# A change to a kernel

A Trainium2 kernel in Tile. Each change is traced through the code before it is run; then its result is given, and at the end why.

## The inputs

The reference program's inputs, by name, type and shape:

~~~text
L0_attn_hidden_states: float32 [8, 2048, 256]
L0_attn_W_in: float32 [256, 1288]
L0_attn_conv_w: float32 [768, 4]
L0_attn_conv_b: float32 [768]
L0_attn_dt_bias: float32 [8]
L0_attn_A_log: float32 [8]
L0_attn_D: float32 [8]
L0_attn_norm_w: float32 [512]
L0_attn_W_out: float32 [512, 256]
L0_ffn_gate_w: float32 [256, 8]
L0_ffn_gate_b: float32 [8]
L0_ffn_expert_w: float32 [8, 256, 256]
L0_ffn_expert_b: float32 [8, 256]
L0_c: float32 [8, 256]
L0_wmod: float32 [256, 1536]
~~~

## The kernel

This version passes the check below.

~~~python
import heapq
from contextlib import ExitStack
import concourse.bass as bass
import concourse.tile as tile
from concourse import mybir
from concourse.bass import ts
from concourse.masks import make_identity, make_upper_triangular
from concourse._compat import with_exitstack
F32 = mybir.dt.float32
AF = mybir.ActivationFunctionType
ALU = mybir.AluOpType
AX = mybir.AxisListType
P = 128
D_STATE = 128
D_CONV = 4
HEADDIM = 64
THRESHOLD = 0.1
EPS = 1e-5
GATE_MIN = 0.25
@with_exitstack
def kernel_body(
    ctx: ExitStack,
    tc: tile.TileContext,
    x: bass.AP,
    w_in: bass.AP,
    conv_w: bass.AP,
    conv_b: bass.AP,
    dt_bias: bass.AP,
    a_log: bass.AP,
    d_skip: bass.AP,
    norm_w: bass.AP,
    w_out: bass.AP,
    gate_w: bass.AP,
    gate_b: bass.AP,
    expert_w: bass.AP,
    expert_b: bass.AP,
    cond: bass.AP,
    wmod: bass.AP,
    out: bass.AP,
):
    nc = tc.nc
    B, L, DM = x.shape
    NPROJ = w_in.shape[1]
    DI = w_out.shape[0]
    NH = dt_bias.shape[0]
    NE = gate_w.shape[1]
    CD = conv_w.shape[0]
    KD = DM // P
    MI = DI // P
    MC = CD // P
    MB, MCC = MI, MI + 1
    T = 512
    NC = T // P
    NSB = L // T
    HALO = D_CONV - 1
    QD = P // NC
    assert NH <= QD and NH == 2 * MI and D_STATE == P and L % T == 0 and DI == NH * HEADDIM and DI <= 512 and CD == DI + 2 * P
    n_names = [0]
    def new(pool, shape, tag, bufs=None):
        n_names[0] += 1
        kw = {} if bufs is None else {"bufs": bufs}
        return pool.tile(shape, F32, tag=tag, name=f"{tag}_{n_names[0]}", **kw)
    const = ctx.enter_context(tc.tile_pool(name="const", bufs=1))
    psum = ctx.enter_context(tc.tile_pool(name="psum", bufs=1, space=bass.MemoryType.PSUM))
    N_BANKS = 8
    MOST = {"ex": 3, "pj": 2, "y": 2, "m": 4}
    ident = new(const, [P, P], "ident")
    make_identity(nc, ident)
    masks = new(const, [P, 2, P], "masks")
    ones, upper = masks[:, 0, :], masks[:, 1, :]
    nc.gpsimd.memset(ones, 1.0)
    make_upper_triangular(nc, upper, val=1.0, diag=True)
    neg_half = new(const, [P, NC], "neg_half")
    nc.gpsimd.memset(neg_half, -0.5)
    io = ctx.enter_context(tc.tile_pool(name="io", bufs=5))
    pb = ctx.enter_context(tc.tile_pool(name="per_batch", bufs=2))
    blk = ctx.enter_context(tc.tile_pool(name="block", bufs=2))
    chk = ctx.enter_context(tc.tile_pool(name="chunk", bufs=2))
    sml = ctx.enter_context(tc.tile_pool(name="small", bufs=2))
    dram = ctx.enter_context(tc.tile_pool(name="dram", bufs=2, space=bass.MemoryType.DRAM))
    order = [(b, s) for b in range(B) for s in range(NSB)]
    def load(b, s):
        xt = new(io, [P, NC, DM], "xt")
        nc.sync.dma_start(out=xt, in_=x[b, ts(s, T), :].rearrange("(c p) d -> p c d", p=P))
        return xt
    def columns(dst, src, first, count):
        nc.sync.dma_start(
            out=dst, in_=src[:, first : first + count].rearrange("(k p) n -> p k n", p=P)
        )
    cond_sb = new(sml, [B, DM], "cond_sb", bufs=1)
    nc.scalar.dma_start(out=cond_sb, in_=cond)
    nc.scalar.activation(cond_sb, cond_sb, AF.Silu)
    wpp = [new(blk, [P, KD, T], "ht1") for _ in range(2)]
    w_in_sb = new(const, [P, KD, NPROJ], "w_in_sb")
    wgate = new(const, [P, KD, 2, DM], "wgate")
    wo_n = new(const, [P, MI, DM], "wo_n")
    we_sb = new(const, [P, KD, NE, DM], "we_sb")
    conv_w_sb = new(const, [P, MC, D_CONV], "conv_w_sb")
    conv_b_sb = new(const, [P, MC], "conv_b_sb")
    norm_sb = new(const, [P, MI], "norm_sb")
    gate_w_sb = new(const, [P, KD, QD], "gate_w_sb")
    nc.gpsimd.memset(gate_w_sb, 0.0)
    d_ch = new(const, [P, MI], "d_ch")
    eb_sb = new(const, [P, NC, DM], "eb_sb")
    nc.gpsimd.memset(eb_sb, 0.0)
    heads = {name: new(const, [P, 1], name) for name in ("dt_bias", "a_log")}
    for t in heads.values():
        nc.gpsimd.memset(t, 0.0)
    heads["gate_b"] = new(const, [P, NE], "gate_b")
    w_dt = new(const, [P, KD, QD], "w_dt")
    nc.gpsimd.memset(w_dt, 0.0)
    a_neg = new(const, [P, 1], "a_neg")
    first_x = new(io, [P, NC, DM], "xt")
    for c in range(NC):
        nc.sync.dma_start(out=first_x[:, c, :], in_=x[0, ts(c, P), :])
    columns(wpp[0], wmod, 0, 2 * DM)
    columns(w_in_sb[:, :, DI:], w_in, DI, NPROJ - DI)
    with nc.allow_non_contiguous_dma(reason="small vectors, an element or a few per partition"):
        nc.sync.dma_start(out=conv_w_sb, in_=conv_w.rearrange("(m p) k -> p m k", p=P))
        nc.sync.dma_start(out=conv_b_sb, in_=conv_b.rearrange("(m p) -> p m", p=P))
        columns(w_in_sb[:, :, :DI], w_in, 0, DI)
        for name, v in (("dt_bias", dt_bias), ("a_log", a_log)):
            for c in range(NC):
                nc.sync.dma_start(
                    out=heads[name][c * QD : c * QD + NH, :], in_=v.unsqueeze(1)
                )
        for q in range(2):
            nc.sync.dma_start(
                out=d_ch[ts(q, HEADDIM), :],
                in_=d_skip.rearrange("(m q) -> q m", q=2)[q].partition_broadcast(HEADDIM),
            )
        second_x = load(*order[1])
        nc.sync.dma_start(out=norm_sb, in_=norm_w.rearrange("(m p) -> p m", p=P))
        nc.sync.dma_start(out=wo_n, in_=w_out.rearrange("(m p) o -> p m o", p=P))
        for g, part in enumerate((2, 5)):
            columns(wgate[:, :, g, :], wmod, part * DM, DM)
        columns(wpp[1], wmod, 3 * DM, 2 * DM)
        nc.sync.dma_start(
            out=gate_w_sb[:, :, :NE], in_=gate_w.rearrange("(k p) e -> p k e", p=P)
        )
    nc.sync.dma_start(out=heads["gate_b"], in_=gate_b.partition_broadcast(P))
    def expert_weights():
        for c in range(NC):
            nc.sync.dma_start(out=eb_sb[c * QD : c * QD + NE, c, :], in_=expert_b)
        for e in range(NE):
            nc.sync.dma_start(
                out=we_sb[:, :, e, :], in_=expert_w[e].rearrange("(k p) o -> p k o", p=P)
            )
            yield 2.0
    def head_weights():
        nc.gpsimd.tensor_copy(w_dt[:, :, :NH], w_in_sb[:, :, DI + CD : NPROJ])
        nc.scalar.activation(a_neg, heads["a_log"], AF.Exp)
        nc.gpsimd.tensor_scalar(a_neg, a_neg, -1.0, None, ALU.mult)
        yield
    events, clock, n_events = [], [0.0], [0]
    def at(time, stage):
        heapq.heappush(events, (time, n_events[0], stage))
        n_events[0] += 1
    def after(delay, stage):
        at(clock[0] + delay, stage)
    def run():
        while events:
            clock[0], _, stage = heapq.heappop(events)
            delay = next(stage, None)
            if delay is not None:
                after(delay, stage)
    free_at, holder = [-1e9 + i for i in range(N_BANKS)], [None] * N_BANKS
    bank_of = {}
    def take(use, count=1):
        while True:
            now = clock[0]
            idle = sorted((t, i) for i, t in enumerate(free_at) if t <= now)
            held = sum(h == use and t > now for h, t in zip(holder, free_at))
            if len(idle) >= count and held + count <= MOST[use]:
                break
            yield 0.2
        got = []
        for _, i in idle[:count]:
            free_at[i], holder[i] = 1e9, use
            got.append(new(psum, [P, 512], f"bank{i}"))
            bank_of[got[-1].tensor.name] = i
        return got[0] if count == 1 else got
    def give(ps):
        free_at[bank_of.pop(ps.tensor.name)] = clock[0] + READ_TIME
    def until(d, *steps):
        while any(step not in d for step in steps):
            yield 0.2
    info = [{} for _ in order]
    gated, carry = {}, {}
    def per_head(t):
        return t.unsqueeze(2).to_broadcast([P, NH, HEADDIM])
    def by_head(t):
        return t.rearrange("p (h d) -> p h d", d=HEADDIM)
    def over(t):
        return t.unsqueeze(2).to_broadcast([P, NC, NE])
    def fetch(n):
        info[n]["x"] = (first_x, second_x)[n] if n < 2 else load(*order[n])
        yield
    mod_pp = new(const, [P, 4, KD, B], "mod_pp")
    ct = new(const, [P, KD, B], "ct")
    def condition():
        for k in range(KD):
            ps = yield from take("m")
            nc.tensor.transpose(ps[:, :B], cond_sb[:, ts(k, P)], ident[:B, :B])
            nc.scalar.copy(ct[:, k, :], ps[:, :B])
            give(ps)
        yield from modulation(0, 30.0)
    def warm():
        ps = yield from take("m")
        yield 40.9
        for _ in range(WARM):
            nc.tensor.matmul(ps[:, :P], ones, upper, start=True, stop=True)
        give(ps)
    def modulation(half, later=1.0):
        ps = yield from take("m")
        for n in range(2):
            for d in range(KD):
                for k in range(KD):
                    nc.tensor.matmul(
                        ps[:, ts(n * KD + d, B)], wpp[half][:, k, n * DM + d * P :][:, :P],
                        ct[:, k, :], start=(k == 0), stop=(k == KD - 1),
                    )
        yield later
        for n in range(2):
            nc.vector.tensor_scalar(
                mod_pp[:, 2 * half + n], ps[:, ts(n, KD * B)].rearrange("p (d b) -> p d b", b=B),
                float(n), None, ALU.add,
            )
        give(ps)
    def output_weights():
        for m in range(MI):
            nc.gpsimd.tensor_scalar(
                wo_n[:, m, :], wo_n[:, m, :], norm_sb[:, m : m + 1], None, ALU.mult
            )
        yield
    def batch_gates(b):
        rows = new(pb, [P, KD, P], "rows", bufs=1)
        nc.vector.tensor_copy(rows, ct[:, :, b : b + 1].to_broadcast([P, KD, P]))
        yield 1.0
        ps = yield from take("m")
        for k in range(KD):
            nc.tensor.matmul(
                ps, rows[:, k, :], wgate[:, k].rearrange("p g n -> p (g n)"),
                start=(k == 0), stop=(k == KD - 1),
            )
        yield 2.5
        sign = new(pb, [P, 2 * DM], "sign", bufs=1)
        gates = new(pb, [P, 2, DM], "gates")
        gf = gates.rearrange("p g n -> p (g n)")
        nc.vector.tensor_scalar(sign, ps, 0.0, 2.0, ALU.is_ge, ALU.mult)
        nc.vector.tensor_scalar(gf, ps, -1.0, None, ALU.mult)
        nc.vector.scalar_tensor_tensor(gf, ps, GATE_MIN, gf, ALU.max, ALU.max)
        nc.vector.scalar_tensor_tensor(gf, sign, -1.0, gf, ALU.add, ALU.mult)
        give(ps)
        yield 3.0
        wo = new(pb, [P, MI, DM], "wo")
        nc.gpsimd.tensor_mul(wo, wo_n, gates[:, 0:1, :].to_broadcast([P, MI, DM]))
        gated[b] = wo, gates[:, 1:2, :]
    def inv_sqrt(res, src, scale):
        n = res.shape[1]
        nc.gpsimd.tensor_scalar(res, src, scale, EPS, ALU.mult, ALU.add)
        nc.gpsimd.tensor_tensor(res, res, neg_half[:, :n], ALU.pow)
    def statistics(src, mv, c):
        stats = new(sml, [P, 6], "stats")
        nc.vector.bn_stats(stats, src[:, c, :])
        nc.vector.bn_aggr(mv[:, c, :], stats)
    def modulated(src, mv, b, half, keep):
        rstd = new(sml, [P, NC], "rstd")
        inv_sqrt(rstd, mv[:, :, 1], 1.0)
        yield 3.0
        shift = new(sml, [P, NC], "shift")
        nc.vector.scalar_tensor_tensor(shift, mv[:, :, 0], -1.0, rstd, ALU.mult, ALU.mult)
        yield 1.5
        xn = new(blk, [P, NC, DM], "xn", bufs=1)
        for c in range(NC):
            nc.scalar.activation(
                xn[:, c, :], src[:, c, :], AF.Identity,
                bias=shift[:, c : c + 1], scale=rstd[:, c : c + 1],
            )
            yield 0.6
        yield 6.0
        ht = new(blk, [P, KD, T], f"ht{half}", bufs=1 + half)
        for d in range(KD):
            ps = yield from take("m")
            for c in range(NC):
                nc.tensor.transpose(ps[:, ts(c, P)], xn[:, c, ts(d, P)], ident)
            yield 1.0
            nc.scalar.activation(
                ht[:, d, :], ps, AF.Identity,
                bias=mod_pp[:, 2 * half, d, b : b + 1],
                scale=mod_pp[:, 2 * half + 1, d, b : b + 1],
            )
            give(ps)
            yield 0.8
        yield 1.0
        keep["ht", half] = ht
    def first_norm(n):
        b, s = order[n]
        d = info[n]
        yield from until(d, "x")
        mv = new(sml, [P, NC, 2], "mv0")
        for c in range(NC):
            statistics(d["x"], mv, c)
            yield 0.6
        yield from modulated(d["x"], mv, b, 0, d)
    def conv(n, m, ps):
        acc = info[n]["xbc"][:, m, :]
        nc.scalar.activation(
            acc, ps, AF.Identity,
            bias=conv_b_sb[:, m : m + 1], scale=conv_w_sb[:, m, HALO : HALO + 1],
        )
        nc.scalar.copy(info[n]["halo"][:, m, :], ps[:, T - HALO :])
        yield 1.1
        for k in range(HALO):
            ahead = HALO - k
            nc.vector.scalar_tensor_tensor(
                acc[:, ahead:], ps[:, : T - ahead], conv_w_sb[:, m, k : k + 1], acc[:, ahead:],
                ALU.mult, ALU.add,
            )
            if k == HALO - 1:
                give(ps)
                info[n]["conv", m] = True
            yield 0.75
    def conv_ahead(n):
        if order[n][1] == 0:
            return
        halo = info[n - 1]["halo"]
        def taps(k):
            return conv_w_sb[:, :, k : k + 1].to_broadcast([P, MC, HALO - k])
        fix = info[n]["fix"] = new(blk, [P, MC, HALO], "fix")
        nc.gpsimd.tensor_mul(fix, halo, taps(0))
        for k in range(1, HALO):
            part = new(sml, [P, MC, HALO], "fix_part")[:, :, : HALO - k]
            nc.gpsimd.tensor_mul(part, halo[:, :, k:], taps(k))
            nc.gpsimd.tensor_add(fix[:, :, : HALO - k], fix[:, :, : HALO - k], part)
            yield 0.8
        info[n]["fixed"] = True
    def project_xbc(n):
        d = info[n]
        yield from until(d, ("ht", 0))
        ht = d["ht", 0]
        after(5.0, conv_ahead(n))
        d["halo"] = new(blk, [P, MC, HALO], "halo")
        d["xbc"] = new(blk, [P, MC, T], "xbc")
        for m in range(MC):
            ps = yield from take("pj")
            for k in range(KD):
                nc.tensor.matmul(
                    ps, w_in_sb[:, k, DI + m * P : DI + (m + 1) * P], ht[:, k, :],
                    start=(k == 0), stop=(k == KD - 1),
                )
            after(2.0, conv(n, m, ps))
            if m == 0:
                after(1.9, steps_of_time(n))
            yield XBC_STEP
    def silu_xbc(n):
        d = info[n]
        yield from until(d, *(("conv", m) for m in range(MC)))
        xbc = d["xbc"]
        if order[n][1] > 0:
            yield from until(d, "fixed")
            nc.vector.tensor_add(xbc[:, :, :HALO], xbc[:, :, :HALO], info[n]["fix"])
            yield 0.4
        for m in range(0, MC, 2):
            nc.scalar.activation(xbc[:, m : m + 2, :], xbc[:, m : m + 2, :], AF.Silu)
            yield 2.0
        d["xbc_silu"] = True
    def silu_z(n, m, ps):
        nc.scalar.activation(info[n]["zs"][:, m, :], ps, AF.Silu)
        info[n]["z_silu", m] = True
        give(ps)
        yield
    def project_z(n):
        d = info[n]
        yield from until(d, "xbc")
        ht = d["ht", 0]
        d["zs"] = new(blk, [P, MI, T], "zs")
        for m in range(MI):
            ps = yield from take("pj")
            for k in range(KD):
                nc.tensor.matmul(
                    ps, w_in_sb[:, k, ts(m, P)], ht[:, k, :],
                    start=(k == 0), stop=(k == KD - 1),
                )
            after(2.2, silu_z(n, m, ps))
            yield Z_STEP
    def steps_of_time(n):
        d = info[n]
        ht = d["ht", 0]
        dt_ps = yield from take("m")
        for k in range(KD):
            for c in range(NC):
                nc.tensor.matmul(
                    dt_ps[ts(c, QD), :P], w_dt[:, k, :], ht[:, k, ts(c, P)],
                    start=(k == 0), stop=(k == KD - 1), skip_group_check=True,
                )
        yield 1.0
        dtv = new(sml, [P, P], "dtv", bufs=1)
        e = new(sml, [P, P], "sp_e", bufs=1)
        u = new(sml, [P, P], "sp_u", bufs=1)
        ln = new(sml, [P, P], "sp_l", bufs=1)
        dt = new(sml, [P, P], "dt", bufs=1)
        nc.vector.tensor_scalar(dtv, dt_ps[:, :P], heads["dt_bias"], None, ALU.add)
        give(dt_ps)
        nc.vector.scalar_tensor_tensor(e, dtv, -1.0, dtv, ALU.mult, ALU.min)
        yield 0.6
        nc.scalar.activation(e, e, AF.Exp)
        yield 0.5
        nc.vector.tensor_scalar(u, e, 1.0, None, ALU.add)
        yield 0.3
        nc.scalar.activation(ln, u, AF.Ln)
        yield 1.8
        nc.vector.scalar_tensor_tensor(u, u, 1.0, e, ALU.subtract, ALU.subtract)
        nc.vector.scalar_tensor_tensor(dt, dtv, 0.0, ln, ALU.max, ALU.add)
        nc.vector.tensor_sub(dt, dt, u)
        cs = new(sml, [P, P], "cs", bufs=1)
        nc.vector.tensor_scalar(u, dt, a_neg, None, ALU.mult)
        nc.vector.tensor_tensor_scan(cs, ones, u, 0.0, ALU.mult, ALU.add)
        yield 4.0
        d["cs_d"] = new(dram, [P, P], "cs_d")
        nc.sync.dma_start(out=d["cs_d"], in_=cs)
        nc.scalar.activation(e, cs, AF.Exp, bias=cs[:, P - 1 : P], scale=-1.0)
        yield 7.0
        t_ps = yield from take("m")
        for i, t in enumerate((dt, cs, e)):
            nc.tensor.transpose(t_ps[:, ts(i, P)], t, ident)
        yield 1.0
        tok_major = d["tok"] = new(sml, [P, 3, NC, NH], "tok_major", bufs=3)
        turned = t_ps[:, : 3 * P].rearrange("p (n c q) -> p n c q", n=3, q=QD)
        nc.vector.tensor_copy(tok_major, turned[:, :, :, :NH])
        give(t_ps)
    def spread(n, c):
        yield from until(info[n], "cs_d")
        wide = info[n]["wide", c] = new(chk, [P, NH, P], "wide")
        nc.sync.dma_start(
            out=wide, in_=info[n]["cs_d"][c * QD : c * QD + NH, :].partition_broadcast(P)
        )
        yield
    def within(n, c):
        d = info[n]
        yield from until(d, "tok", ("wide", c))
        xbc, tok_major, wide = d["xbc"], d["tok"], d["wide", c]
        tok = ts(c, P)
        bt, ct_ = xbc[:, MB, tok], xbc[:, MCC, tok]
        w = new(chk, [P, NH, P], "w", bufs=3)
        for h in range(NH):
            nc.scalar.activation(
                w[:, h, :], wide[:, h, :], AF.Relu, bias=tok_major[:, 1, c, h : h + 1], scale=-1.0
            )
            if h % 4 == 3:
                yield 1.6
        yield from until(d, "xbc_silu")
        x_ps, b_ps = yield from take("m", 2)
        for m in range(MI):
            nc.tensor.transpose(x_ps[:, ts(m, P)], xbc[:, m, tok], ident)
        nc.tensor.transpose(b_ps[:, :P], bt, ident)
        nc.tensor.matmul(b_ps[:, P : 2 * P], bt, ct_, start=True, stop=True)
        nc.scalar.activation(wide, wide, AF.Exp)
        nc.scalar.activation(w, w, AF.Exp, scale=-1.0)
        yield 1.2
        xdt = new(chk, [P, DI], "xdt", bufs=3)
        nc.vector.tensor_tensor(
            by_head(xdt), by_head(x_ps[:, :DI]), per_head(tok_major[:, 0, c, :]), ALU.mult
        )
        both = new(chk, [P, 2, P], "both")
        nc.vector.tensor_mul(both, b_ps[:, : 2 * P].rearrange("p (n i) -> p n i", n=2), masks)
        bm, sm = both[:, 0, :], both[:, 1, :]
        give(x_ps)
        give(b_ps)
        last = s_of(n) == NSB - 1 and c == NC - 1
        yield 1.0
        if not last:
            xdec = new(chk, [P, DI], "xdec", bufs=1)
            nc.gpsimd.tensor_tensor(
                by_head(xdec), by_head(xdt), per_head(tok_major[:, 2, c, :]), ALU.mult
            )
        yield 0.6
        nc.vector.tensor_tensor(w, w, sm[:, None, :].to_broadcast([P, NH, P]), ALU.mult)
        yield 1.8
        cw = new(chk, [P, NH, P], "cw", bufs=3)
        nc.gpsimd.tensor_tensor(cw, wide, ct_[:, None, :].to_broadcast([P, NH, P]), ALU.mult)
        yield 2.0
        if c > 0:
            yield from until(d, ("state", c - 1))
        elif s_of(n) > 0:
            yield from until(info[n - 1], ("state", NC - 1))
        yield 3.5
        state = carry.get("state") if (s_of(n), c) != (0, 0) else None
        if not last:
            st_ps = yield from take("m")
            nc.tensor.matmul(st_ps[:, :DI], bm, xdec, start=True, stop=True)
            behind = new(blk, [P, DI], "state", bufs=4)
            if state is not None:
                nc.gpsimd.tensor_tensor(
                    by_head(behind), by_head(state), per_head(wide[:, :, P - 1]), ALU.mult
                )
            carry["state"] = behind
        d["state", c] = True
        d["parts", c] = [(xdt, w)] if state is None else [(xdt, w), (state, cw)]
        yield 1.5
        if not last:
            if state is None:
                nc.vector.tensor_copy(behind, st_ps[:, :DI])
            else:
                nc.vector.tensor_add(behind, st_ps[:, :DI], behind)
            give(st_ps)
        if c % 2:
            yield 1.5
            yield from outputs(n, c - 1)
    def outputs(n, first):
        d = info[n]
        xbc, g = d["xbc"], d["zs"]
        pair = yield from take("y", 2)
        for j, y_ps in enumerate(pair):
            parts = d["parts", first + j]
            for i, (lhs, rhs) in enumerate(parts):
                for h in range(NH):
                    m, q = divmod(h, 2)
                    nc.tensor.matmul(
                        y_ps[ts(q, HEADDIM), ts(m, P)], lhs[:, ts(h, HEADDIM)], rhs[:, h, :],
                        start=(i == 0 and m == 0), stop=(i == len(parts) - 1),
                        skip_group_check=True,
                    )
        yield from until(d, *(("z_silu", m) for m in range(MI)))
        for j, y_ps in enumerate(pair):
            c = first + j
            tok = ts(c, P)
            yield 1.4
            y = y_ps.rearrange("p (m t) -> p m t", m=MI)
            for m in range(MI):
                nc.vector.scalar_tensor_tensor(
                    y[:, m, :], xbc[:, m, tok], d_ch[:, m : m + 1], y[:, m, :],
                    ALU.mult, ALU.add,
                )
            nc.vector.tensor_tensor(g[:, :, tok], y, g[:, :, tok], ALU.mult)
            give(y_ps)
            yield 1.8
            if c == 0:
                d["sqs"] = new(sml, [P, NC, P], "sqs", bufs=1)
            sq = new(chk, [P, MI, P], "sq", bufs=1)
            nc.scalar.activation(sq, g[:, :, tok], AF.Square)
            yield 0.8
            nc.gpsimd.tensor_add(sq[:, 0:2, :], sq[:, 0:2, :], sq[:, 2:4, :])
            nc.gpsimd.tensor_add(d["sqs"][:, c, :], sq[:, 0, :], sq[:, 1, :])
            d["y", c] = True
    def s_of(n):
        return order[n][1]
    def output(n):
        b, s = order[n]
        d = info[n]
        yield from until(d, *(("y", c) for c in range(NC)))
        wo = gated[b][0]
        yield 5.0
        s_ps = yield from take("m")
        for c in range(NC):
            nc.tensor.transpose(s_ps[:, ts(c, P)], d["sqs"][:, c, :], ident)
        yield 1.2
        ms = new(sml, [P, NC], "ms")
        nc.vector.tensor_reduce(ms, s_ps.rearrange("p (c t) -> p c t", c=NC), AX.X, ALU.add)
        give(s_ps)
        yield 0.9
        rs = new(sml, [P, NC], "rs")
        inv_sqrt(rs, ms, 1.0 / DI)
        yield 1.0
        d["mv"] = new(sml, [P, NC, 2], "mv1")
        for c in range(NC):
            o_ps = yield from take("m")
            for m in range(MI):
                nc.tensor.matmul(
                    o_ps[:, :DM], d["zs"][:, m, ts(c, P)], wo[:, m, :],
                    start=(m == 0), stop=(m == MI - 1),
                )
            after(2.2, residual(n, c, o_ps, rs))
            yield OUT_STEP
    def residual(n, c, o_ps, rs):
        x1 = info[n]["x"]
        nc.vector.scalar_tensor_tensor(
            x1[:, c, :], o_ps[:, :DM], rs[:, c : c + 1], x1[:, c, :], ALU.mult, ALU.add
        )
        give(o_ps)
        statistics(x1, info[n]["mv"], c)
        info[n]["x1", c] = True
        yield
    def gate_weights(n):
        b, s = order[n]
        d = info[n]
        yield from until(d, *(("x1", c) for c in range(NC)))
        yield from modulated(d["x"], d["mv"], b, 1, d)
        ht = d["ht", 1]
        yield 4.0
        lg_ps = yield from take("m")
        for k in range(KD):
            for c in range(NC):
                nc.tensor.matmul(
                    lg_ps[ts(c, QD), :P], gate_w_sb[:, k, :], ht[:, k, ts(c, P)],
                    start=(k == 0), stop=(k == KD - 1), skip_group_check=True,
                )
        yield 1.2
        head = new(sml, [P, P], "head", bufs=1)
        nc.scalar.copy(head, lg_ps[:, :P])
        yield 3.5
        nc.tensor.transpose(lg_ps[:, P : 2 * P], head, ident)
        yield 1.0
        lg = new(sml, [P, NC, NE], "lg")
        red = new(sml, [P, NC], "red")
        wsum = new(sml, [P, NC], "wsum")
        nc.vector.tensor_add(
            lg,
            lg_ps[:, P : 2 * P].rearrange("p (c q) -> p c q", q=QD)[:, :, :NE],
            heads["gate_b"][:, None, :].to_broadcast([P, NC, NE]),
        )
        give(lg_ps)
        nc.vector.tensor_reduce(red, lg, AX.X, ALU.max)
        nc.vector.tensor_sub(lg, lg, over(red))
        yield 1.5
        nc.scalar.activation(lg, lg, AF.Exp)
        yield 1.2
        nc.vector.tensor_reduce(red, lg, AX.X, ALU.add)
        nc.vector.reciprocal(red, red)
        nc.vector.tensor_mul(lg, lg, over(red))
        wt = d["wt"] = new(sml, [P, NC, QD], "wt")
        nc.gpsimd.memset(wt[:, :, NE:], 0.0)
        w = wt[:, :, :NE]
        nc.vector.scalar_tensor_tensor(w, lg, THRESHOLD, lg, ALU.is_ge, ALU.mult)
        nc.vector.tensor_reduce(wsum, w, AX.X, ALU.add)
        nc.vector.scalar_tensor_tensor(wsum, wsum, 0.0, wsum, ALU.is_equal, ALU.add)
        nc.vector.reciprocal(wsum, wsum)
        nc.vector.tensor_mul(w, w, over(wsum))
        yield 8.0
        wt_ps = yield from take("m")
        nc.tensor.transpose(wt_ps[:, :P], wt.rearrange("p c q -> p (c q)"), ident)
        yield 1.0
        d["wtt"] = new(sml, [P, P], "wtt")
        nc.scalar.copy(d["wtt"], wt_ps[:, :P])
        give(wt_ps)
    def weighted(n, c, e, ps, res):
        wt = info[n]["wt"]
        per = 512 // DM
        for q in range(per):
            nc.vector.scalar_tensor_tensor(
                res, ps[:, ts(q, DM)], wt[:, c, e + q : e + q + 1], res, ALU.mult, ALU.add
            )
            if q == per - 1:
                give(ps)
            yield 0.5
        if e + per == NE:
            b, s = order[n]
            nc.gpsimd.tensor_mul(res, res, gated[b][1][:, 0, :])
            x1 = info[n]["x"]
            nc.gpsimd.tensor_add(x1[:, c, :], x1[:, c, :], res)
            if c == NC - 1:
                yield 1.5
                nc.sync.dma_start(
                    out=out[b, ts(s, T), :].rearrange("(c p) d -> p c d", p=P), in_=x1
                )
    def experts(n):
        d = info[n]
        yield from until(d, "wtt")
        ht, wtt = d["ht", 1], d["wtt"]
        per = 512 // DM
        res = new(blk, [P, NC, DM], "res")
        half = P // 2
        pair = yield from take("m", 2)
        for j in range(2):
            for q, b_ps in enumerate(pair):
                rows = ts(q, half)
                nc.tensor.matmul(
                    b_ps[:, ts(j, DM)], wtt[rows, :], eb_sb[rows, 2 * q + j, :],
                    start=True, stop=True,
                )
        yield 1.2
        for q, b_ps in enumerate(pair):
            nc.scalar.copy(res[:, 2 * q : 2 * q + 2, :].rearrange("p c o -> p (c o)"), b_ps)
            give(b_ps)
            yield 0.6
        for c in range(NC):
            for e in range(0, NE, per):
                ps = yield from take("ex")
                for k in range(KD):
                    nc.tensor.matmul(
                        ps, ht[:, k, ts(c, P)],
                        we_sb[:, k, e : e + per, :].rearrange("p e o -> p (e o)"),
                        start=(k == 0), stop=(k == KD - 1),
                    )
                after(2.2, weighted(n, c, e, ps, res[:, c, :]))
                yield PERIOD / NC / (NE // per)
    READ_TIME = 4.5
    WARM = 15
    PERIOD, XBC_STEP, Z_STEP, OUT_STEP = 70.0, 6.0, 3.5, 4.4
    STARTS = (
        (fetch, -20.0), (first_norm, -9.0), (project_xbc, 11.5), (project_z, 42.0),
        (silu_xbc, 47.5), (output, 128.0), (gate_weights, 156.0), (experts, 198.0),
    )
    at(-30.0, condition())
    at(-30.0, warm())
    at(12.0, head_weights())
    at(60.0, expert_weights())
    at(20.0, output_weights())
    at(30.0, modulation(1))
    for n in range(len(order)):
        start = n * PERIOD
        for stage, delay in STARTS:
            at(start + delay, stage(n))
        if order[n][1] == 0:
            at(start + 40.0, batch_gates(order[n][0]))
        for c in range(NC):
            at(start + c * PERIOD / NC + 44.0, spread(n, c))
            at(start + c * PERIOD / NC + 54.0, within(n, c))
    run()
_INS = [
    "L0_attn_hidden_states", "L0_attn_W_in", "L0_attn_conv_w", "L0_attn_conv_b",
    "L0_attn_dt_bias", "L0_attn_A_log", "L0_attn_D", "L0_attn_norm_w", "L0_attn_W_out",
    "L0_ffn_gate_w", "L0_ffn_gate_b", "L0_ffn_expert_w", "L0_ffn_expert_b", "L0_c", "L0_wmod",
]
def kernel(**inputs):
    import numpy as _np
    import concourse.bacc as _bacc
    import concourse.tile as _tile
    from concourse import mybir as _mybir
    from concourse.bass_utils import run_bass_kernel_spmd as _run
    nc = _bacc.Bacc("TRN2", target_bir_lowering=False, num_devices=1)
    arrays, args = {}, []
    for name in _INS:
        a = _np.ascontiguousarray(inputs[name])
        arrays[f"in_{name}_dram"] = a
        args.append(
            nc.dram_tensor(
                f"in_{name}_dram", a.shape, _mybir.dt.from_np(a.dtype), kind="ExternalInput"
            ).ap()
        )
    shape = inputs[_INS[0]].shape
    args.append(nc.dram_tensor("out_0_dram", shape, F32, kind="ExternalOutput").ap())
    with _tile.TileContext(nc) as tc:
        kernel_body(tc, *args)
    r = _run(nc, [arrays], core_ids=[0])
    return r.results[0]["out_0_dram"]
~~~

## The check

Each version is built for the chip and then run in the instruction-level simulator with its race detector on. The run must end, and the outputs must be finite and agree with the reference within bounds. A version can fail by a data race, a semaphore race, a deadlock, NaN or inf, wrong values, a read of memory that it has not written, or a refusal by the build. The simulator fills memory that was never written with NaN and refuses most reads of bytes that still belong to an earlier tile. Tile gives a tile its slot at its first write; tiles of one tag take their slots in the order in which the code first writes them, while other ready work may be reordered; a deadlock over slots is found when the kernel is built.

## Change 1, to the kernel above

~~~diff
--- before.py
+++ after.py
@@ -7,6 +7,7 @@
 from concourse.masks import make_identity, make_upper_triangular
 from concourse._compat import with_exitstack
 F32 = mybir.dt.float32
+U16 = mybir.dt.uint16
 AF = mybir.ActivationFunctionType
 ALU = mybir.AluOpType
 AX = mybir.AxisListType
@@ -56,10 +57,10 @@
     QD = P // NC
     assert NH <= QD and NH == 2 * MI and D_STATE == P and L % T == 0 and DI == NH * HEADDIM and DI <= 512 and CD == DI + 2 * P
     n_names = [0]
-    def new(pool, shape, tag, bufs=None):
+    def new(pool, shape, tag, bufs=None, dtype=F32):
         n_names[0] += 1
         kw = {} if bufs is None else {"bufs": bufs}
-        return pool.tile(shape, F32, tag=tag, name=f"{tag}_{n_names[0]}", **kw)
+        return pool.tile(shape, dtype, tag=tag, name=f"{tag}_{n_names[0]}", **kw)
     const = ctx.enter_context(tc.tile_pool(name="const", bufs=1))
     psum = ctx.enter_context(tc.tile_pool(name="psum", bufs=1, space=bass.MemoryType.PSUM))
     N_BANKS = 8
@@ -264,35 +265,58 @@
         stats = new(sml, [P, 6], "stats")
         nc.vector.bn_stats(stats, src[:, c, :])
         nc.vector.bn_aggr(mv[:, c, :], stats)
-    def modulated(src, mv, b, half, keep):
+    def split(xn, turned, c):
+        halves = new(blk, [P, 2, DM], "halves", bufs=3, dtype=U16)
+        nc.gpsimd.tensor_copy(halves, xn.bitcast(U16).rearrange("p (d n) -> p n d", n=2))
+        yield 1.2
+        nc.sync.dma_start(out=turned[ts(c, P)], in_=halves)
+    def modulated(src, mv, b, half, keep, first=False):
         rstd = new(sml, [P, NC], "rstd")
         inv_sqrt(rstd, mv[:, :, 1], 1.0)
         yield 3.0
         shift = new(sml, [P, NC], "shift")
         nc.vector.scalar_tensor_tensor(shift, mv[:, :, 0], -1.0, rstd, ALU.mult, ALU.mult)
         yield 1.5
-        xn = new(blk, [P, NC, DM], "xn", bufs=1)
+        ht = new(blk, [P, KD, T], f"ht{half}", bufs=1 + half)
+        if first:
+            banks = yield from take("m", KD)
+        else:
+            turned = new(dram, [T, 2, DM], "turned", dtype=U16)
         for c in range(NC):
+            xn = new(blk, [P, DM], "xn")
             nc.scalar.activation(
-                xn[:, c, :], src[:, c, :], AF.Identity,
-                bias=shift[:, c : c + 1], scale=rstd[:, c : c + 1],
+                xn, src[:, c, :], AF.Identity, bias=shift[:, c : c + 1], scale=rstd[:, c : c + 1]
             )
             yield 0.6
-        yield 6.0
-        ht = new(blk, [P, KD, T], f"ht{half}", bufs=1 + half)
-        for d in range(KD):
-            ps = yield from take("m")
-            for c in range(NC):
-                nc.tensor.transpose(ps[:, ts(c, P)], xn[:, c, ts(d, P)], ident)
+            if first:
+                for d, ps in enumerate(banks):
+                    nc.tensor.transpose(ps[:, ts(c, P)], xn[:, ts(d, P)], ident)
+            else:
+                after(0.5, split(xn, turned, c))
+        if first:
             yield 1.0
-            nc.scalar.activation(
-                ht[:, d, :], ps, AF.Identity,
-                bias=mod_pp[:, 2 * half, d, b : b + 1],
-                scale=mod_pp[:, 2 * half + 1, d, b : b + 1],
-            )
-            give(ps)
-            yield 0.8
-        yield 1.0
+            for d, ps in enumerate(banks):
+                nc.scalar.activation(
+                    ht[:, d, :], ps, AF.Identity,
+                    bias=mod_pp[:, 2 * half, d, b : b + 1],
+                    scale=mod_pp[:, 2 * half + 1, d, b : b + 1],
+                )
+                give(ps)
+                yield 0.8
+        else:
+            yield 4.5
+            nc.sync.dma_start(
+                out=ht.bitcast(U16), in_=turned.rearrange("t n d -> (t n) d"), transpose=True
+            )
+            yield TURN_TIME
+            for d in range(KD):
+                nc.scalar.activation(
+                    ht[:, d, :], ht[:, d, :], AF.Identity,
+                    bias=mod_pp[:, 2 * half, d, b : b + 1],
+                    scale=mod_pp[:, 2 * half + 1, d, b : b + 1],
+                )
+                yield 0.8
+            yield 1.0
         keep["ht", half] = ht
     def first_norm(n):
         b, s = order[n]
@@ -302,7 +326,7 @@
         for c in range(NC):
             statistics(d["x"], mv, c)
             yield 0.6
-        yield from modulated(d["x"], mv, b, 0, d)
+        yield from modulated(d["x"], mv, b, 0, d, n == 0)
     def conv(n, m, ps):
         acc = info[n]["xbc"][:, m, :]
         nc.scalar.activation(
@@ -685,11 +709,12 @@
                 after(2.2, weighted(n, c, e, ps, res[:, c, :]))
                 yield PERIOD / NC / (NE // per)
     READ_TIME = 4.5
+    TURN_TIME = 8.0
     WARM = 15
     PERIOD, XBC_STEP, Z_STEP, OUT_STEP = 70.0, 6.0, 3.5, 4.4
     STARTS = (
-        (fetch, -20.0), (first_norm, -9.0), (project_xbc, 11.5), (project_z, 42.0),
-        (silu_xbc, 47.5), (output, 128.0), (gate_weights, 156.0), (experts, 198.0),
+        (fetch, -30.0), (first_norm, -18.0), (project_xbc, 11.5), (project_z, 42.0),
+        (silu_xbc, 47.5), (output, 128.0), (gate_weights, 156.0), (experts, 206.0),
     )
     at(-30.0, condition())
     at(-30.0, warm())
@@ -700,7 +725,7 @@
     for n in range(len(order)):
         start = n * PERIOD
         for stage, delay in STARTS:
-            at(start + delay, stage(n))
+            at(start + delay + (9.0 if stage is first_norm and n == 0 else 0.0), stage(n))
         if order[n][1] == 0:
             at(start + 40.0, batch_gates(order[n][0]))
         for c in range(NC):
~~~

### Trace

1. The diff, in order.
- `U16` is added, and `new` gains `dtype=F32`.
- New `split`: tile `halves` [P,2,DM] u16 (pool `block`, 3 slots), a gpsimd copy, and a sync DMA into `turned[ts(c, P)]`.
- `modulated`: `ht` is created earlier. `xn` becomes [P,DM] per chunk with 2 slots. With `first`, KD banks of use "m" are held together. Otherwise a DRAM tile `turned` [T,2,DM] u16 (pool `dram`, bufs=2) is transposed by DMA into `ht`, then scaled in place.
- `first_norm` passes `n == 0`.
- `TURN_TIME` is added; fetch, first_norm and experts are moved; n=0's first_norm gets +9.

2. Sizes. `experts` fills a 512-column bank with j in 0..1 of width DM, so DM=256 and KD=2. T=512, NC=4, P=128. `DI <= 512`, NH=2·MI and HEADDIM=64 are taken at DI=512, MI=4, MC=6.

3. Does the u16 route rebuild the same floats? `xn.bitcast(U16)` is [128,512], element 2d+n being half n of column d. The rearrange to `p n d` gives halves[p,n,d]. Chunk c goes to rows 128c..128c+127 of `turned`, so turned[t,n,d] is half n of token t, column d. As `(t n) d` it is [1024,256] with row 2t+n. Transposed, row d holds at column 2t+n half n of token t, which is exactly ht[d,t] as u16 pairs. First row: t=0, columns 0 and 1; middle: t=256, columns 512 and 513; last: t=511, columns 1022 and 1023. `ht.bitcast(U16)` is [128,2,1024], with d = 128k+p. Values agree if the destination's middle dimension counts blocks of 128 columns, the only reading that matches sizes.

4. Is the gpsimd copy bit-exact? Elements are u16 on both sides; 65535 is below 2^24, so even an fp32 passage keeps each value, and no NaN pattern arises from an integer. Both operands are in SBUF.

5. Is the transpose legal? The Trainium skill's DMA page asks for HWDGE, an SBUF destination, 2-byte elements, partition multiples of 16 and 32-byte alignment. `nc.sync` is HWDGE, u16 is 2 bytes, 1024 and 256 are multiples of 16 and 128, and ht's rows are 2048 bytes. The dtype list names bf16 and fp16; u16 has that width. The skill does not say whether a three-dimensional destination is accepted; no printed line refuses it. That remains a risk.

6. Can two transposes corrupt each other? All are issued from sync, one stream, and Tile orders transposing DMAs. Remote writes do not occur here.

7. Is every byte of `turned` written in code order before the transpose? Let chunk 3's activation be at time t. `yield 0.6`, then `after(0.5, ...)`: its copy is emitted at t+1.1 and its DMA at t+2.3. The main generator leaves the loop at t+0.6 and emits the transpose at t+5.1. Chunk 0's DMA is 1.8 earlier still. `split` never calls `take` or `until`, so this order is fixed. Tile then adds the DRAM write-to-read waits, as the same-pool `cs_d` shape needs between its DMA and `wide`.

8. Can `xn` with two slots be overwritten early or block? Chunk 0's activation is at t, its copy emitted at t+1.1; chunk 2's activation is at t+1.2. Chunk 3 at t+1.8 follows chunk 1's copy at t+1.7. Each reader precedes the reuse. Even otherwise, the copy needs only its `xn` and a `halves` slot, so no cycle would form. `halves` has three slots for four chunks; chunk 3's waits for chunk 0's DMA, emitted at t+2.3, before chunk 3's copy at t+2.9. That DMA needs only `turned`.

9. Does `ht0`, with one slot, close a cycle now that its first write is a sync DMA? For n that write is emitted near 70n−18+2.4+4.5+2.4+4.5 = 70n−4.2. The prior reader `project_z(n-1)` starts at 70n−28 and its fourth matmul group, held back by the limit of two "pj" banks, is near 70n−12; `steps_of_time(n-1)` is earlier still. These readers precede it and none needs a later sync DMA. `ht1` has two slots: the write for n=0 near 170 follows both `modulation` readers of `wpp`, at −30 and 30. The write for n+2 near 70n+310 follows `experts(n)`, ending near 70n+276.

10. Is `mod_pp` written before the first path reads it? n=0: −9, statistics 2.4, then 3 and 1.5, gives −2.1. `condition` starts `modulation(0, 30.0)` at −30, writing at 0.0. The loop ends at 0.3 and the activation comes at 1.3, so the write precedes it. Margin is smaller but positive.

11. Are two "m" banks available at −2.1? `modulation(0)` and `warm` hold one each; `condition`'s two were freed at −25.5. Held 2 plus 2 equals MOST 4. Each bank receives four 128-column transposes in chunk order; none accumulates, and the bank is read only afterwards, with Tile ordering bank accesses.

12. Do the moved starts overrun? The `xt` slot of n is released after its output DMA, near 70n+281; fetch n+5 is at 70n+320. `ht0` is ready near 70n+6.4, before 11.5. `wtt` is near 70n+199, before experts at 206, and `until` guards both. `first_norm` and `gate_weights` sit at different phases of 70, so their `xn` streams do not mix.

13. SBUF: `xn` falls from 4096 to 2048 bytes and `halves` adds 3072, a growth of 1024. With NE=8, NPROJ=1288 and B=8 the totals are const 41696, io 20480, per_batch 15360, block 75136, chunk 45056, small 10880: 208608 of about 212,800. It fits under those sizes, with about 4,200 left.

14. Weighing. Layout, order, slots and banks all close. The riskiest new access is the transpose into `ht.bitcast(U16)`: `yield 4.5` places it after all four `turned` writes, and the half-interleaving restores the floats. The residual doubt is a build refusal of its three-dimensional u16 destination. The forecast is a pass.

Verdict before the run: it passes the check (chance of passing: 75 in 100).

### Result

The version passed the check.

## Why change 1 passed

A near version read memory that it had not written, or went out of bounds:

~~~text
RuntimeError: Attempt to read data for sbuf tensor mod_pp_24_145 (id: 29) accessed memory that's uninitialized
~~~

From that version to this one:

~~~diff
--- before.py
+++ after.py
@@ -726,5 +726,5 @@
         start = n * PERIOD
         for stage, delay in STARTS:
-            at(start + delay, stage(n))
+            at(start + delay + (9.0 if stage is first_norm and n == 0 else 0.0), stage(n))
         if order[n][1] == 0:
             at(start + 40.0, batch_gates(order[n][0]))
~~~

The riskiest place is the first block's read of `mod_pp`. `modulation(0, 30.0)` starts at -30 and emits both writes of its half at 0.0. The change starts `first_norm` at -18 and, when `first`, drops the `yield 6.0` before the scaling. Without the added term, n = 0 goes: statistics to -15.6, `yield 3.0` and `yield 1.5` to -11.1, four chunks to -8.7, `yield 1.0` to -7.7. There `nc.scalar.activation` reads `mod_pp` as bias and scale, 7.7 ahead of the code that writes it.

Tile draws a read-after-write dependency only on a write that the code has already issued, so this read waits for nothing. That matches the near version's message, which names `mod_pp_24_145` as uninitialized; the reader is likely this activation.

`(9.0 if stage is first_norm and n == 0 else 0.0)` puts the start back at -9 and the read at 1.3, after 0.0. Before the change the read came at 7.3. The rule comes from the code's event order and the message. Later blocks read `mod_pp` well after 0.0.

The trace in hindsight. The forecast was right, and step 10 decides it: its -2.1, 0.3 and 1.3 against the write at 0.0 recount correctly, and the near run fails on exactly that tile. It did not work out that a start at -18 would read at -7.7.

Step 3 is false in "the only reading that matches sizes": d = 2p+k also fills 128 by 2 rows; the pass settles that values agree in the simulator. Step 5's doubt about the three-dimensional u16 destination is settled for the build; a chip run is not run. The orders in steps 7 and 8, the banks in step 11 and the 208608 bytes in step 13 recount.

To carry over. When a change moves a stage's start or removes delays in an event-ordered Tile kernel, recompute when the first iteration emits its reads of each once-written constant tile, and compare that with when the setup stage emits the write.
